# A change to a kernel

A Trainium2 kernel in raw Bass. Each change is traced through the code before it is run; then its result is given, and at the end why.

## The inputs

From the reference program:

~~~python
kernel_name = 'mk_gnn_ffn_d1_gnn_r8_b69f6c'
~~~

The reference program's inputs, by name, type and shape:

~~~text
x: float32 [6250, 256]
src: int32 [106250]
dst: int32 [106250]
edge_attr3_1x1: float32 [106250, 1, 1]
L0_gnn_W: float32 [256, 256]
L0_gnn_w_att_src: float32 [1, 4, 64]
L0_gnn_w_att_dst: float32 [1, 4, 64]
L0_ffn_Wr: float32 [256, 8]
L0_ffn_br: float32 [8]
L0_ffn_W1: float32 [8, 256, 256]
L0_ffn_b1: float32 [8, 256]
L0_ffn_g1: float32 [8, 256]
L0_ffn_be1: float32 [8, 256]
L0_ffn_m1: float32 [8, 256]
L0_ffn_v1: float32 [8, 256]
L0_ffn_W2: float32 [8, 256, 256]
L0_ffn_b2: float32 [8, 256]
L0_ffn_g2: float32 [8, 256]
L0_ffn_be2: float32 [8, 256]
L0_ffn_m2: float32 [8, 256]
L0_ffn_v2: float32 [8, 256]
L0_ffn_Wo: float32 [8, 256, 256]
L0_ffn_bo: float32 [8, 256]
~~~

## The kernel

This version passes the check below. Parts that the changes do not touch are left out, as marked.

~~~python
from contextlib import ExitStack
import concourse.bass as bass
from concourse import mybir
ALU = mybir.AluOpType
ACT = mybir.ActivationFunctionType
AX = mybir.AxisListType
F32 = mybir.dt.float32
I32 = mybir.dt.int32
U32 = mybir.dt.uint32
F32R = mybir.dt.float32r
BF16 = mybir.dt.bfloat16
P = 128
NT = 125
D = 256
KC = D // P
H = 4
# ... lines 17 to 19 left out
TE = 18
# ... lines 21 to 26 left out
BIG = 1e37
TINY = 1e-30
RING = 2
# ... lines 30 to 35 left out
MAXIMA_STEPS = 16
SUMS_STEPS = 16
GATE_STEPS = 3
class Pair:
    def __init__(self, k, off):
        self.k, self.off = k, off
    @property
    def n(self):
        return self.off if isinstance(self.k, int) else self.k * 2 + self.off
    @property
    def half(self):
        return self.off // 2 if isinstance(self.k, int) else self.k + self.off // 2
    @property
    def par(self):
        return self.off % 2
    def begins(self, d):
        return isinstance(self.k, int) and self.off < d
    def within(self, count):
        return not isinstance(self.k, int) or self.off < count
    def __add__(self, d):
        return Pair(self.k, self.off + d)
def over_pairs(eng, lo, hi, body, peel=0, tail=0):
    first, hi = lo, hi - tail
    for n in range(peel):
        if first < hi:
            body(Pair(0, first))
            first += 1
    turns = (hi - first) // 2
    if turns > 0:
        with eng.Fori(0, turns) as k:
            body(Pair(k, first))
            body(Pair(k, first + 1))
# ... lines 68 to 79 stand in the diff
    def __init__(self, eng, sem):
        self.eng, self.sem, self.base, self.count = eng, sem, 0, 0
    def start(self, base):
        self.base, self.count = base, 0
    def did(self, ins):
        ins.then_inc(self.sem, 1)
        self.count += 1
    def settle(self, alone=None):
        self.eng.wait_ge(self.sem, self.base + self.count)
        if alone is not None:
            self.eng.sem_inc(alone, 1)
def gnn_ffn_kernel(nc, x, src, dst, dist, W, att_src, att_dst, Wr, br, W1, b1, g1, be1, m1, v1, W2, b2, g2, be2,
# ... lines 92 to 94 left out
    TILES = N // NT
    NP = TILES // 2
    EB = E // NT
    assert NP * 2 * NT == N and EB * NT == E and TILES + 1 <= P and NP >= 4
    EPAD = (-(E + WIN)) % P
    PADDED = E + WIN + EPAD
    with ExitStack() as ctx:
        def sb(name, shape, dt=F32):
            return ctx.enter_context(nc.sbuf_tensor(name, shape, dt))
        def bank(name):
            return ctx.enter_context(nc.psum_tensor(name, [P, 512], F32))
        def sem(name):
            return ctx.enter_context(nc.semaphore(name))
# ... lines 108 to 111 left out
        ident = sb("ident", [P, P])
# ... lines 113 to 122 left out
        eps_ln = sb("eps_ln", [P, 1])
# ... lines 124 to 137 left out
        gath = sb("gath", [P, RING, 2, TE, ROW])
# ... lines 139 to 144 left out
        src_win = sb("src_win", [P, RING, 2, TE], U32)
        dst_win = sb("dst_win", [P, RING, 2, TE], I32)
        dist_win = sb("dist_win", [P, RING, 2, TE])
        x_res = sb("x_res", [P, RING, 2, D])
# ... lines 149 to 158 left out
        nval = sb("nval", [P, 2, TH])
        nmax = sb("nmax", [P, 2, H])
        zmax = sb("zmax", [P, 2, H])
        edm = sb("edm", [P, 2, 2 * H])
        edm_rest = sb("edm_rest", [P, 2, 2 * H])
        edm_parts = sb("edm_parts", [P, PARTS, 2, 2 * H], BF16)
        z = sb("z", [P, 2 * TE, H])
        lz = sb("lz", [P, 2 * TE, H])
        wgt = sb("wgt", [P, 2 * TE, H])
        rden = sb("rden", [P, 2, H])
        stats = sb("stats", [P, 2, 6])
# ... lines 170 to 175 stand in the diff
        rsub = sb("rsub", [P, 2, EX])
        rexp = sb("rexp", [P, 2, EX])
        rmax = sb("rmax", [P, 2])
        rsum = sb("rsum", [P, 2])
        rinv = sb("rinv", [P, 2])
        gate = sb("gate", [P, RING, 2, EX])
        gate_t = sb("gate_t", [EX, 2, NT])
        h1 = sb("h1", [P, KC, 2, NT])
        h2 = sb("h2", [P, KC, 2, NT])
        bankA, bankB, bankC = bank("bankA"), bank("bankB"), bank("bankC")
        bankE = [bank("bankE0"), bank("bankE1")]
        bankH1, bankH2, bankY = bank("bankH1"), bank("bankH2"), bank("bankY")
        attn_in, small_in, pads_src = sem("attn_in"), sem("small_in"), sem("pads_src")
        weights_in = sem("weights_in")
        consts = sem("consts")
        dve_step = sem("dve_step")
        act_step = sem("act_step")
        fills = sem("fills")
        wx_ready, bn_turned, bn_sum, bn_root, bn_ready = (
            sem("wx_ready"), sem("bn_turned"), sem("bn_sum"), sem("bn_root"), sem("bn_ready"))
        t_x = [sem("t_x0"), sem("t_x1")]
# ... lines 197 to 204 stand in the diff
        win_in = [sem("win_in0"), sem("win_in1")]
        x_in = [sem("x_in0"), sem("x_in1")]
        dst_row_in = sem("dst_row_in")
        rows_in = [sem("rows_in0"), sem("rows_in1")]
        esrc_kept = sem("esrc_kept")
        ends_ready, onehot_kept = sem("ends_ready"), sem("onehot_kept")
        rel_ready, turn_done, turn_kept, seg_done, back_done = (
            sem("rel_ready"), sem("turn_done"), sem("turn_kept"), sem("seg_done"), sem("back_done"))
        onehot_ready, onehotT_ready, nodes_done, edm_ready, edge_done = (
            sem("onehot_ready"), sem("onehotT_ready"), sem("nodes_done"), sem("edm_ready"), sem("edge_done"))
        logit_ready, ex_ready, msg_ready, hi_ready, lo_ready, agg_done = (
# ... lines 216 to 251 left out
        def general(eng, path):
            eng.wait_ge(p_ready, 1)
            flag = eng.value_load(plan_i[0:1, P:P + 1], min_val=0, max_val=2 * P)
            with eng.If(flag > 0):
                path()
        xin = x_res
        xnt = x1
        ft_rows = gath[:, 0, 0, 0:4, :].rearrange("p (r u) c -> p r u c", r=2)
        dst_all = gath[:, 1, 0, :, :].rearrange("p t c -> p (t c)")[:, 0:EB].bitcast(I32)
# ... lines 261 to 268 left out
        J = TILES + 1
# ... lines 270 to 273 left out
        first_dst = sb("first_dst", [P, J])
# ... lines 275 to 277 left out
        block = ctx.enter_context(nc.Block())
        PER_WIN = 16 * 6
        PER_ROWS = 16 * 2 * TE
        @block.sync
        def _(sp):
            sp.dma_start(wx[:, :, 0:D], W.rearrange("(c k) n -> k c n", k=P)).then_inc(attn_in, 16)
            sp.dma_start(att[:, 0, :], att_src.rearrange("a h c -> a (h c)").broadcast_to([P, D])).then_inc(attn_in, 16)
            sp.dma_start(att[:, 1, :], att_dst.rearrange("a h c -> a (h c)").broadcast_to([P, D])).then_inc(attn_in, 16)
            def load_x(g):
                if not g.begins(2):
                    sp.wait_ge(t_norm, g.n * 2 - 2)
# ... lines 289 to 294 stand in the diff
            sp.dma_start(dist_pad[0:E].rearrange("(a b) -> a b", a=NT),
# ... lines 296 to 302 stand in the diff
            sp.wait_ge(pads_src, 16 * 7)
            sp.dma_start(dst_prev[0:NT, :], dst_pad[0:E].rearrange("(a b) -> a b", a=NT)).then_inc(p_in, 16)
            over_pairs(sp, 2, NP, load_x)
            sp.wait_ge(t_stored[0], 16 * ((NP + 1) // 2))
            sp.wait_ge(t_stored[1], 16 * (NP // 2))
            sp.nop().then_inc(table_ready, 1)
            def path():
                sp.sem_inc(res_free, 1)
                with sp.Fori(0, TILES) as j:
                    sp.wait_ge(res_ready, j + 1)
                    sp.dma_start(table2[bass.ds(j * NT, NT), :], gp_res[0:NT, :]).then_inc(res_stored, 16)
# ... lines 314 to 332 left out
            def load_dst_row(g, c):
                if not g.begins(1) or c:
                    sp.wait_ge(onehotT_ready, g.n * 4 + c)
                    sp.sem_inc(passed, 1)
                first = sp.value_load(plan_i[0:1, bass.ds(g.n * 2 + c // 2, 1)], min_val=0, max_val=E)
                sp.dma_start(dst_row[:], dst_pad[bass.ds(first + 1 + (c % 2) * (WIN // 2), WIN // 2)].rearrange("(a t) -> a t", a=1).broadcast_to([P, WIN // 2])
                             ).then_inc(dst_row_in, 16)
            def store(f):
                sp.wait_ge(y_added, f.n * YS + YS)
                sp.sem_inc(passed, 1)
                sp.dma_start(out_pairs[f.n], x1[0:NT, f.par, :, :]).then_inc(out_stored[f.par], 16)
            load_windows(Pair(0, 0))
            load_dst_row(Pair(0, 0), 0)
# ... lines 346 to 352 stand in the diff
                    sp.sem_inc(passed, 1)
                    load_windows(g + 2)
                if f is not None and not f.begins(1):
                    store(f + -1)
                if a is not None:
                    for c in range(1, 4):
                        load_dst_row(a, c)
                if reload:
                    sp.wait_ge(xn_ready, g.n * 2 + 2)
                    sp.sem_inc(passed, 1)
                    load_res(g + 2)
                if a is not None and (a + 1).within(NP):
                    load_dst_row(a + 1, 0)
            over_stages(sp, NP, body, tail=1)
            store(Pair(0, NP - 1))
            sp.wait_ge(out_stored[0], 16 * ((NP + 1) // 2))
            sp.wait_ge(out_stored[1], 16 * (NP // 2))
        @block.gpsimd
        def _(pool):
            pool.memset(ident[:], 1.0).then_inc(consts, 1)
# ... lines 373 to 375 left out
            pool.memset(eps_ln[:], LN_EPS).then_inc(consts, 1)
            pool.wait_ge(consts, 3)
            pool.affine_select(out=ident[:], in_=ident[:], compare_op=ALU.is_equal, fill=0.0, base=0,
# ... lines 379 to 384 left out
            pool.wait_ge(p_block, 1)
            pool.indirect_dma_start(blk[0:J, :], None, dst.rearrange("(a b) -> a b", a=NT),
                                    bass.IndirectOffsetOnAxis(blk_i[0:J, 0:1].bitcast(U32), 0)).then_inc(p_fetched, 16)
            def path():
                pool.wait_ge(table_ready, 1)
                pool.sem_inc(tile_go, 1)
                with pool.Fori(0, TILES) as j:
                    with pool.Fori(0, CH) as i:
                        pool.wait_ge(max_free, j * CH + i + 1)
                        pool.dma_start(gp_src[:], src_pad[bass.ds(i * P, P)].rearrange("(p a) -> p a", a=1).bitcast(U32)).then_inc(max_in, 16)
                        pool.dma_start(gp_dst_row, dst_pad[bass.ds(i * P + 1, P)].rearrange("(a e) -> a e", a=1).broadcast_to([P, P])).then_inc(max_in, 16)
# ... lines 396 to 400 left out
                    with pool.Fori(0, CH) as i:
# ... lines 402 to 405 left out
                        pool.dma_start(gp_dst_row, dst_pad[bass.ds(i * P + 1, P)].rearrange("(a e) -> a e", a=1).broadcast_to([P, P])).then_inc(sum_in, 16)
# ... lines 407 to 415 left out
            def gather(g):
                pool.wait_ge(win_in[g.par], (g.half + 1) * PER_WIN)
                pool.sem_inc(passed, 1)
                for u in range(2):
                    if not g.begins(2):
# ... lines 421 to 426 left out
            over_pairs(pool, 0, NP, gather, peel=2)
        @block.tensor
        def _(pe):
            pe.wait_ge(consts, 9)
            pe.wait_ge(small_in, 16 * 13)
            for l in range(2):
                mm = pe.transpose(bankC[:, l * 80:l * 80 + 80], bn_rows[0:80, l, :], ident[0:80, 0:80])
            mm.then_inc(bn_turned, 1)
            def turn_x(g):
                pe.wait_ge(t_norm, g.n * 2 + 2)
                if not g.begins(1):
                    pe.wait_ge(t_xT, g.n)
                for u in range(2):
                    for c in range(KC):
                        mm = pe.transpose(bankA[:, (u * KC + c) * NT:(u * KC + c + 1) * NT],
                                          xnt[0:NT, g.par, u, c * P:(c + 1) * P], ident[0:NT, 0:NT])
                mm.then_inc(t_turned, 1)
            def project(g):
                pe.wait_ge(t_xT, g.n + 1)
                if not g.begins(1):
                    pe.wait_ge(t_rows, g.n * 2)
                for u in range(2):
                    for c in range(KC):
                        mm = pe.matmul(bankE[u][0:NT, 0:ROWX], xT[:, g.par, c, u, :], wx[:, c, :],
                                       start=(c == 0), stop=(c == KC - 1))
# ... lines 452 to 462 stand in the diff
            pe.matmul(bankH2[0:1, 0:J], startf[0:J, :], ident[0:J, 0:J], start=True, stop=True)
            pe.matmul(bankH2[0:1, P:P + 1], bad1[0:NT, :], ones[0:NT, 0:1], start=True, stop=True).then_inc(p_flag, 1)
            def turn_logits(g):
                pe.wait_ge(rel_ready, g.n + 1)
                pe.wait_ge(esrc_kept, g.n + 1)
                for u in range(2):
                    pe.transpose(bankA[0:TH, u * 2 * P:u * 2 * P + P], esrc[:, u, :], ident[:, :])
                    mm = pe.transpose(bankA[0:TH, u * 2 * P + P:(u + 1) * 2 * P],
                                      rel[:, u, :, :].rearrange("p t h -> p (t h)"), ident[:, :])
                mm.then_inc(turn_done, 1)
            def turn_back(g):
                pe.wait_ge(seg_done, g.n + 1)
                for u in range(2):
                    pe.transpose(bankB[:, (u * 2) * TH:(u * 2 + 1) * TH], scan_end[:, u, :], ident[0:TH, 0:TH])
                    mm = pe.transpose(bankB[:, (u * 2 + 1) * TH:(u * 2 + 2) * TH], change[:, u, 1:P + 1],
                                      ident[0:TH, 0:TH])
# ... lines 479 to 512 left out
            def turn_x1(g):
                pe.wait_ge(xn_ready, g.n * 2 + 2)
                for u in range(2):
                    for c in range(KC):
                        mm = pe.transpose(bankA[:, (c * 2 + u) * NT:(c * 2 + u + 1) * NT],
                                          xn[0:NT, u, c * P:(c + 1) * P], ident[0:NT, 0:NT])
# ... lines 519 to 527 left out
            def turn_gate(f):
                pe.wait_ge(gate_ready, f.n + 1)
                for u in range(2):
                    mm = pe.transpose(bankC[0:EX, u * NT:(u + 1) * NT], gate[0:NT, f.par, u, :], ident[0:NT, 0:NT])
                mm.then_inc(gateT_done, 1)
            def out_bias(f):
                pe.wait_ge(gateT_kept, f.n + 1)
                if not f.begins(1):
# ... lines 536 to 548 left out
            def layer1(f, e, between):
                if e or not f.begins(1):
# ... lines 551 to 553 left out
                layer(w1, e, lambda c: xT[:, f.par, c, :, :].rearrange("p u n -> p (u n)"), bankH1, between).then_inc(h1_done, 1)
            def layer2(f, e, between):
                pe.wait_ge(h1_kept, f.n * EX + e + 1)
                if e or not f.begins(1):
                    pe.wait_ge(h2_kept, f.n * EX + e)
                layer(w2, e, lambda c: h1[:, c, :, :].rearrange("p u n -> p (u n)"), bankH2, between).then_inc(h2_done, 1)
            def layer3(f, e, between):
                pe.wait_ge(h2_kept, f.n * EX + e + 1)
                pe.wait_ge(y_added, f.n * YS + e + 1)
                for u in range(2):
                    for c in range(KC):
                        mm = pe.matmul(bankY[0:NT, u * D:(u + 1) * D], h2[:, c, u, :], wo[:, e * KC + c, :],
                                       start=(c == 0), stop=(c == KC - 1))
                        if u * KC + c < 2 * KC - 1:
                            between()
# ... lines 569 to 575 stand in the diff
                        for _ in range(SMALL_RUN):
                            next(small, None)
                    if f is not None:
                        layer1(f, s, between if s == 7 else nothing)
                        if s == 0:
                            route(f)
                        if s == 1:
                            turn_gate(f)
                        if s == 2:
                            out_bias(f)
                    if a is not None:
                        if s == 2:
                            turn_logits(a)
                        if s == 4:
                            turn_back(a)
                    if f is not None and (s >= 1 or not f.begins(1)):
                        layer2(*before(f, s, 1), between)
                    if g is not None and s == 7:
                        turn_x1(g)
                    if f is not None and (s >= 2 or not f.begins(1)):
                        layer3(*before(f, s, 2), between)
                    for _ in small:
                        pass
                    if g is not None and 2 <= s < 2 + CHUNKS:
                        aggregate(g, s - 2)
            def path():
                with pe.Fori(0, TILES) as j:
                    pe.wait_ge(tile_go, j + 1)
                    pe.sem_inc(passed, 1)
                    with pe.Fori(0, CH) as i:
                        pe.wait_ge(max_rows, i * 16 + 16)
                        for h in range(H):
                            mm = pe.matmul(bankA[0:NT, h * P:(h + 1) * P], gp_rows[:, D + h:D + h + 1].broadcast_to([P, NT]),
                                           ident[:, :], start=True, stop=True)
# ... lines 610 to 617 left out
            over_stages(pe, NP, body)
            last = Pair(0, NP - 1)
            layer2(last, EX - 1, nothing)
            layer3(last, EX - 2, nothing)
            layer3(last, EX - 1, nothing)
        @block.scalar
        def _(act):
            act.dma_start(wr[:], Wr.rearrange("(c k) e -> k c e", k=P)).then_inc(small_in, 16)
            act.dma_start(br_row[:], br.rearrange("(a e) -> a e", a=1)).then_inc(small_in, 16)
            act.dma_start(bo_rows[:], bo).then_inc(small_in, 16)
            for l, params in enumerate(((b1, g1, be1, m1, v1), (b2, g2, be2, m2, v2))):
                for i, prm in enumerate(params):
                    act.dma_start(bn_rows[16 * i:16 * i + 16, l, :], prm.rearrange("e (c k) -> (e c) k", k=P)).then_inc(small_in, 16)
            for buf, dram in ((w1, W1), (w2, W2), (wo, Wo)):
                act.dma_start(buf[:], dram.rearrange("e (c k) n -> k (e c) n", k=P)).then_inc(weights_in, 16)
# ... lines 633 to 639 stand in the diff
                    act.wait_ge(t_ft, g.n * 2 - 2)
                act.activation(xT[:, g.par, :, :, :].rearrange("p c u n -> p u c n"),
                               bankA[:, 0:2 * KC * NT].rearrange("p (u c n) -> p u c n", u=2, c=KC),
                               ACT.Copy).then_inc(t_xT, 1)
            def keep_rows(g):
                act.wait_ge(t_ft, g.n * 2 + 2)
                if not g.begins(2):
                    act.wait_ge(t_stored[g.par], g.half * 16)
                for u in range(2):
                    act.activation(ft_rows[0:NT, g.par, u, :], bankE[u][0:NT, 0:ROW], ACT.Copy).then_inc(act_step, 1)
                    act.activation(edst[0:NT, bass.ds(g.n * 2 + u, 1), :].rearrange("p a h -> p (a h)"),
# ... lines 651 to 654 left out
            root(Pair(0, 0))
            root(Pair(0, 1))
            keep_xT(Pair(0, 0))
# ... lines 658 to 661 left out
            over_pairs(act, 2, NP, turn, peel=2)
            keep_xT(Pair(0, NP - 1))
            keep_rows(Pair(0, NP - 2))
            keep_rows(Pair(0, NP - 1))
            act.wait_ge(bn_sum, 1)
            act.activation(bn_cols[:, :, 4, :], bn_cols[:, :, 4, :], ACT.Sqrt).then_inc(bn_root, 1)
# ... lines 668 to 674 left out
            def keep_onehot(g, c):
                act.wait_ge(onehot_ready, g.n * 2 + c // 2 + 1)
                if c or not g.begins(1):
# ... lines 678 to 680 left out
            def keep_high(g, c):
                act.wait_ge(msg_ready, g.n * CHUNKS + c + 1)
                if c or not g.begins(1):
# ... lines 684 to 689 left out
            def root1(g, u):
                act.wait_ge(var_ready, g.n * 2 + u + 1)
                act.activation(std[0:NT, u:u + 1], mv[0:NT, u, 1:2], ACT.Sqrt, bias=eps_ln[0:NT, :]).then_inc(std_ready, 1)
# ... lines 693 to 701 left out
            def relu(f, e, l, done, target, source):
                act.wait_ge(done, f.n * EX + e + 1)
                kept = h1_kept if l == 0 else h2_kept
                for hc in range(KC):
                    ins = act.activation(target[:, hc, :, :].rearrange("p u n -> p (u n)"),
                                         source[:, hc * 2 * NT:(hc + 1) * 2 * NT], ACT.Relu,
                                         bias=bn_shift[:, l, e * KC + hc:e * KC + hc + 1],
                                         scale=bn_scale[:, l, e * KC + hc:e * KC + hc + 1])
                ins.then_inc(kept, 1)
            def relu1(f, e):
                if e or not f.begins(1):
                    act.wait_ge(h2_done, f.n * EX + e)
                relu(f, e, 0, h1_done, h1, bankH1)
            def relu2(f, e):
# ... lines 716 to 722 stand in the diff
                    if g is not None and s == 1:
                        exp_logits(g)
                    if f is not None:
                        if s == 0:
                            exp_route(f)
                        relu1(f, s)
                        if s == 1:
                            keep_gate(f)
                    if a is not None and s == 2:
                        keep_turned(a)
                    if g is not None and s == 7:
                        keep_x1T(g)
                    if f is not None and (s >= 1 or not f.begins(1)):
                        relu2(*before(f, s, 1))
                    if a is not None and s == 1:
                        keep_esrc(a)
                    if g is not None:
                        if 1 <= s < 1 + CHUNKS:
                            keep_high(g, s - 1)
                        if 2 <= s < 1 + CHUNKS:
                            keep_onehot(g, s - 1)
                        if s == 6:
                            root1(g, 1)
                    if a is not None and s == 7:
                        keep_onehot(a, 0)
# ... lines 748 to 754 left out
            over_stages(act, NP, body)
            relu2(Pair(0, NP - 1), EX - 1)
        @block.vector
        def _(dve):
# ... lines 759 to 763 left out
            own.did(dve.tensor_copy(bound[:], bound_i[:]))
            own.did(dve.memset(change[:], 1.0))
            dve.wait_ge(attn_in, 48)
            for c in range(KC):
                for k in range(2):
                    own.did(dve.tensor_tensor(att_prod, wx[:, c, 0:D], att[:, k, :], ALU.mult))
                    own.settle()
                    ins = dve.tensor_reduce(wx[:, c, D + k * H:D + (k + 1) * H],
                                            att_prod.rearrange("p (h c) -> p h c", h=H), AX.X, ALU.add)
                    if c == KC - 1 and k == 1:
                        ins.then_inc(wx_ready, 1)
# ... lines 775 to 804 stand in the diff
            own.settle()
            own.did(dve.tensor_scalar(blkf[0:J, :], coarse[0:J, :], -1.0, 0.0, ALU.add, ALU.max))
# ... lines 807 to 818 stand in the diff
            own.did(dve.tensor_reduce(bad1[0:NT, :], scr2[0:NT, :], AX.X, ALU.max))
            own.settle()
            dve.nop().then_inc(p_row, 1)
            dve.wait_ge(bn_turned, 1)
            own.did(dve.tensor_copy(bn_cols[:].rearrange("p l k c -> p (l k c)"), bankC[:, 0:2 * 5 * EX * KC]))
            own.settle()
            dve.tensor_scalar(bn_cols[:, :, 4, :], bn_cols[:, :, 4, :], BN_EPS, None, ALU.add).then_inc(bn_sum, 1)
            dve.wait_ge(p_flag, 1)
            own.did(dve.tensor_copy(plan_f[:, 0:J], bankH2[0:1, 0:J]))
            own.did(dve.tensor_copy(plan_f[:, P:P + 1], bankH2[0:1, P:P + 1]))
            own.settle()
            own.did(dve.tensor_tensor(plan_f[:, 2 * P:2 * P + TILES], plan_f[:, 1:J], plan_f[:, 0:TILES], ALU.subtract))
# ... lines 831 to 838 left out
            own.did(dve.tensor_copy(plan_i[:, 0:J], plan_f[:, 0:J]))
            own.did(dve.tensor_copy(plan_i[:, P:P + 1], plan_f[:, P:P + 1]))
            own.settle()
            dve.nop().then_inc(p_ready, 1)
            dve.wait_ge(bn_root, 1)
            own.did(dve.reciprocal(bn_cols[:, :, 4, :], bn_cols[:, :, 4, :]))
            own.did(dve.tensor_tensor(bn_shift[:], bn_cols[:, :, 0, :], bn_cols[:, :, 3, :], ALU.subtract))
            own.settle()
            own.did(dve.tensor_tensor(bn_scale[:], bn_cols[:, :, 1, :], bn_cols[:, :, 4, :], ALU.mult))
            own.settle()
            own.did(dve.tensor_tensor(bn_shift[:], bn_shift[:], bn_scale[:], ALU.mult))
# ... lines 850 to 853 left out
            def path():
# ... lines 855 to 857 left out
                with dve.Fori(0, TILES) as j:
# ... lines 859 to 865 left out
                    with dve.Fori(0, CH) as i:
                        mine.start(tile_base + i * MAX_STEPS + 1)
                        dve.wait_ge(max_in, i * 32 + 32)
                        mine.did(dve.tensor_scalar(gp_away[0:NT], gp_dst_row[0:NT], here, -BIG, ALU.not_equal, ALU.mult))
                        dve.wait_ge(max_spread, j * CH + i + 1)
                        mine.settle()
                        mine.did(dve.tensor_tensor(gp_val[0:NT], bankA[0:NT, 0:H * P].rearrange("n (h e) -> n h e", h=H),
                                                   gp_away[0:NT].unsqueeze(1).broadcast_to([NT, H, P]), ALU.add))
# ... lines 874 to 883 left out
                    mine.did(dve.scalar_tensor_tensor(gp_edm[0:NT, H:2 * H], gp_zmax[0:NT], SLOPE, gp_zmax[0:NT], ALU.mult, ALU.max))
                    mine.settle(alone=passed)
                    with dve.Fori(0, CH) as i:
                        mine.start(tile_base + CH * MAX_STEPS + 3 + i * SUM_STEPS)
                        dve.wait_ge(sum_in, i * 64 + 64)
                        mine.did(dve.tensor_scalar(gp_rel[:], gp_dst[:], base[:, bass.ds(j, 1)], None, ALU.subtract))
# ... lines 890 to 896 left out
                        mine.did(dve.scalar_tensor_tensor(gp_l, gp_z, SLOPE, gp_z, ALU.mult, ALU.max))
                        mine.settle()
                        mine.did(dve.tensor_tensor(gp_l, gp_l, bankB[:, H:2 * H], ALU.subtract))
# ... lines 900 to 902 left out
                        mine.did(dve.tensor_scalar(gp_w, gp_rows[:, D:ROW], gp_dist[:], None, ALU.mult))
                        mine.settle()
                        rows = gp_rows[:, 0:D].rearrange("e (h c) -> e h c", h=H)
                        dve.tensor_tensor(rows, rows, gp_w.unsqueeze(2).broadcast_to([P, H, DH]), ALU.mult).then_inc(sum_msg, 1)
# ... lines 907 to 912 left out
                    mine.did(dve.reciprocal(gp_den[0:NT], gp_den[0:NT]))
# ... lines 914 to 916 left out
                    dve.tensor_tensor(gp_res[0:NT, 0:D].rearrange("n (h c) -> n h c", h=H),
                                      gp_acc[0:NT, 0:D].rearrange("n (h c) -> n h c", h=H),
                                      gp_den[0:NT].unsqueeze(2).broadcast_to([NT, H, DH]), ALU.mult).then_inc(res_ready, 1)
# ... lines 920 to 922 left out
            def shift_dst(g):
                dve.wait_ge(win_in[g.par], (g.half + 1) * PER_WIN)
                for u in range(2):
                    ins = dve.tensor_scalar(rel[:, u, :, :], dst_win[:, g.par, u, :].unsqueeze(2).broadcast_to([P, TE, H]),
                                            base[:, bass.ds(g.n * 2 + u, 1)], None,
                                            ALU.subtract)
                ins.then_inc(rel_ready, 1)
            def segments(g):
# ... lines 931 to 933 left out
                own.did(dve.tensor_scalar(reset[:], change[:, :, 0:P], -BIG, None, ALU.mult))
                own.settle()
                for u in range(2):
                    ins = dve.tensor_tensor_scan(scan[:, u, :], reset[:, u, :], turned[:, u, 0, :], -BIG, ALU.add, ALU.max)
                own.did(ins)
                own.settle()
                dve.tensor_tensor(scan_end[:], scan[:], change[:, :, 1:P + 1], ALU.mult).then_inc(seg_done, 1)
            def in_parts(whole, rest, parts, done):
                own.did(dve.tensor_copy(parts[0], whole))
                own.settle()
                own.did(dve.tensor_tensor(rest, whole, parts[0], ALU.subtract))
# ... lines 945 to 947 left out
                dve.tensor_tensor(parts[2], rest, parts[1], ALU.subtract).then_inc(done, 1)
# ... lines 949 to 953 left out
            def make_onehot(g, u):
                dve.wait_ge(rel_ready, g.n + 1)
                if not g.begins(1):
                    dve.wait_ge(onehot_kept, g.n * CHUNKS - 2 + 2 * u)
                dve.tensor_tensor(onehot_b[:, u, :, :], iota[:].unsqueeze(1).broadcast_to([P, TE, NT]),
                                  rel[:, u, :, 0:1].broadcast_to([P, TE, NT]), ALU.is_equal).then_inc(onehot_ready, 1)
# ... lines 960 to 964 left out
            def node_maxima(g):
# ... lines 966 to 968 left out
                own.did(dve.tensor_scalar(nmask[0:NT], cols[:, :, PARTS * H:NCOL], -1.0, BIG, ALU.add, ALU.mult))
                own.settle()
                own.did(dve.tensor_tensor(flat, cols[:, :, 2 * H:3 * H], nmask[0:NT].broadcast_to([NT, 2 * TE, H]), ALU.add))
# ... lines 972 to 981 left out
                own.did(dve.scalar_tensor_tensor(edm[0:NT, :, H:2 * H], zmax[0:NT], SLOPE, zmax[0:NT], ALU.mult, ALU.max))
                own.settle()
                in_parts(edm[0:NT], edm_rest[0:NT], [edm_parts[0:NT, i] for i in range(PARTS)], edm_ready)
            def logits(g):
# ... lines 986 to 990 left out
                own.did(dve.scalar_tensor_tensor(lz[:], z[:], SLOPE, z[:], ALU.mult, ALU.max))
                own.settle()
                own.did(dve.tensor_tensor(lz[:], lz[:], cols[:, :, 1, :], ALU.subtract))
                own.settle()
                dve.tensor_scalar(lz[:], lz[:], 0.0, None, ALU.min).then_inc(logit_ready, 1)
            def weigh(g):
                dve.wait_ge(ex_ready, g.n + 1)
                own.did(dve.tensor_tensor(wgt[:], gath[:, g.par, :, :, D:ROW].rearrange("p u t h -> p (u t) h"),
                                          dist_win[:, g.par, :, :].rearrange("p u t -> p (u t)").unsqueeze(2).broadcast_to([P, 2 * TE, H]), ALU.mult))
                own.settle()
            def messages(g, c):
                u, cols = c // 2, (c % 2) * TC
                rows = gath[:, g.par, u, cols:cols + TC, 0:D].rearrange("p t (h c) -> p t h c", h=H)
                dve.tensor_tensor(rows, rows, wgt[:, u * TE + cols:u * TE + cols + TC, :].unsqueeze(3).broadcast_to([P, TC, H, DH]),
                                  ALU.mult).then_inc(msg_ready, 1)
            def low_part(g, c):
                dve.wait_ge(hi_ready, g.n * CHUNKS + c + 1)
                whole = gath[:, g.par, c // 2, (c % 2) * TC:(c % 2 + 1) * TC, :]
                dve.tensor_tensor(msg_lo[:], whole, msg_hi[:].bitcast(F32), ALU.subtract).then_inc(lo_ready, 1)
            def residual(g, u):
# ... lines 1011 to 1014 left out
                own.did(dve.reciprocal(rden[0:NT, u, :], rden[0:NT, u, :]))
                own.settle()
                if not g.begins(2):
                    dve.wait_ge(out_stored[g.par], g.half * 16)
                own.did(dve.tensor_tensor(x1[0:NT, g.par, u, :].rearrange("n (h c) -> n h c", h=H),
                                          bankE[u][0:NT, 0:D].rearrange("n (h c) -> n h c", h=H),
                                          rden[0:NT, u, :].unsqueeze(2).broadcast_to([NT, H, DH]), ALU.mult))
# ... lines 1022 to 1024 left out
                own.did(dve.bn_stats(stats[0:NT, u, :], x1[0:NT, g.par, u, :]))
                own.settle(alone=passed)
                dve.bn_aggr(mv[0:NT, u, :], stats[0:NT, u, :]).then_inc(var_ready, 1)
            def norm1(g, u):
                dve.wait_ge(std_ready, g.n * 2 + u + 1)
                own.did(dve.reciprocal(rstd[0:NT, u:u + 1], std[0:NT, u:u + 1]))
                own.settle()
                dve.tensor_scalar(xn[0:NT, u, :], x1[0:NT, g.par, u, :], mv[0:NT, u, 0:1], rstd[0:NT, u:u + 1],
                                  ALU.subtract, ALU.mult).then_inc(xn_ready, 1)
            def gates(f):
# ... lines 1035 to 1038 left out
                dve.tensor_tensor(rsub[0:NT], r, rmax[0:NT, :].unsqueeze(2).broadcast_to([NT, 2, EX]), ALU.subtract
# ... lines 1040 to 1043 left out
                own.did(dve.reciprocal(rinv[0:NT, :], rsum[0:NT, :]))
                own.settle()
                dve.tensor_tensor(gate[0:NT, f.par], rexp[0:NT], rinv[0:NT, :].unsqueeze(2).broadcast_to([NT, 2, EX]), ALU.mult
                                  ).then_inc(gate_ready, 1)
            def add_y(f, k):
                dve.wait_ge(y_done, f.n * YS + k + 1)
                if k:
                    dve.wait_ge(y_added, f.n * YS + k)
                acc = x1[0:NT, f.par, :, :]
                if k == 0:
                    dve.wait_ge(gate_ready, f.n + 1)
                    dve.tensor_tensor(acc.rearrange("n u c -> n (u c)"), bankY[0:NT, :], acc.rearrange("n u c -> n (u c)"),
                                      ALU.add).then_inc(y_added, 1)
                    return
                for u in range(2):
                    ins = dve.scalar_tensor_tensor(acc[:, u, :], bankY[0:NT, u * D:(u + 1) * D], gate[0:NT, f.par, u, k - 1:k],
# ... lines 1060 to 1067 stand in the diff
                    if f is not None and s == 0:
                        gates(f)
                    if g is not None:
                        if s == 1:
                            logits(g)
                            weigh(g)
                        if 1 <= s < 1 + CHUNKS:
                            messages(g, s - 1)
                    if f is not None and s == 2:
                        add_y(f, 0)
                    if g is not None and s == 5:
                        residual(g, 0)
                    if a is not None and s == 5:
                        split_maxima(a)
                    if g is not None and 2 <= s < 2 + CHUNKS:
                        low_part(g, s - 2)
                    if a is not None:
                        if s == 3:
                            segments(a)
                        if s in (3, 4):
                            make_onehot_t(a, s - 3)
                        if s in (5, 6):
                            make_onehot(a, s - 5)
                        if s == 6:
                            make_onehot_t(a, 2)
                    if g is not None:
                        if s == 6:
                            residual(g, 1)
                            norm1(g, 0)
                        if s == 7:
                            norm1(g, 1)
                    if a is not None and s == 7:
                        make_onehot_t(a, 3)
                        node_maxima(a)
                    if f is not None and (s >= 2 or not f.begins(1)):
                        pair, expert = before(f, s, 2)
                        add_y(pair, expert + 1)
                assert own.count == (MAXIMA_STEPS * (a is not None) + SUMS_STEPS * (g is not None)
                                     + GATE_STEPS * (f is not None)), own.count
            over_stages(dve, NP, body)
            add_y(Pair(0, NP - 1), EX - 1)
            add_y(Pair(0, NP - 1), EX)
INS = ["x", "src", "dst", "edge_attr3_1x1", "L0_gnn_W", "L0_gnn_w_att_src", "L0_gnn_w_att_dst", "L0_ffn_Wr", "L0_ffn_br",
# ... lines 1111 to 1125 left out
~~~

## The check

Each version is built for the chip and then run in the instruction-level simulator with its race detector on. The run must end, and the outputs must be finite and agree with the reference within bounds. A version can fail by a data race, a semaphore race, a deadlock, NaN or inf, wrong values, a read of memory that it has not written, or a refusal by the build. The simulator fills memory that was never written with NaN and refuses most reads of bytes that still belong to an earlier tile.

## Change 1, to the kernel above

~~~diff
--- before.py
+++ after.py
@@ -68,12 +68,11 @@
     for n in range(hi - (hi - first) % 2, hi + tail):
         body(Pair(0, n))
 def over_stages(eng, pairs, body, tail=0):
-    body(None, None, Pair(0, 0), (0, 0, 0))
-    body(None, Pair(0, 0), None, (1, 0, 0))
-    body(None, None, Pair(0, 1), (1, 1, 0))
-    over_pairs(eng, 0, pairs - 2, lambda f: body(f, f + 1, f + 2, (f.n + 2, f.n + 1, f.n)), peel=1, tail=tail)
-    body(Pair(0, pairs - 2), Pair(0, pairs - 1), None, (pairs, pairs - 1, pairs - 2))
-    body(Pair(0, pairs - 1), None, None, (pairs, pairs, pairs - 1))
+    body(None, None, Pair(0, 0))
+    body(None, Pair(0, 0), Pair(0, 1))
+    over_pairs(eng, 0, pairs - 2, lambda f: body(f, f + 1, f + 2), peel=1, tail=tail)
+    body(Pair(0, pairs - 2), Pair(0, pairs - 1), None)
+    body(Pair(0, pairs - 1), None, None)
 def before(f, s, steps):
     return (f, s - steps) if s >= steps else (f + -1, s - steps + EX)
 class Chain:
@@ -170,6 +169,8 @@
         mv = sb("mv", [P, 2, 2])
         std = sb("std", [P, 2])
         rstd = sb("rstd", [P, 2])
+        t_mv = sb("t_mv", [P, RING, 2, 2])
+        t_root = sb("t_root", [P, RING, 2])
         xn = sb("xn", [P, 2, D])
         x1 = sb("x1", [P, RING, 2, D])
         xT = sb("xT", [P, RING, KC, 2, NT])
@@ -197,8 +198,8 @@
         t_var, t_std, t_norm, t_turned, t_xT, t_ft, t_rows = (
             sem("t_var"), sem("t_std"), sem("t_norm"), sem("t_turned"), sem("t_xT"), sem("t_ft"), sem("t_rows"))
         t_stored = [sem("t_stored0"), sem("t_stored1")]
-        p_in, p_first, p_coarse, p_block, p_fetched, p_row, p_flag, p_ready = (
-            sem("p_in"), sem("p_first"), sem("p_coarse"), sem("p_block"), sem("p_fetched"), sem("p_row"),
+        p_all, p_in, p_first, p_coarse, p_block, p_fetched, p_row, p_flag, p_ready = (
+            sem("p_all"), sem("p_in"), sem("p_first"), sem("p_coarse"), sem("p_block"), sem("p_fetched"), sem("p_row"),
             sem("p_flag"), sem("p_ready"))
         setup_done = sem("setup_done")
         passed = sem("passed")
@@ -289,6 +290,7 @@
                 sp.dma_start(xin[0:NT, g.par, :, :], x_pairs[g.n]).then_inc(t_x[g.par], 16)
             load_x(Pair(0, 0))
             load_x(Pair(0, 1))
+            sp.dma_start(dst_all[0:NT, :], dst.rearrange("(a b) -> a b", a=NT)).then_inc(p_all, 16)
             sp.wait_ge(fills, 1)
             sp.dma_start(dst_pad[1:1 + E].rearrange("(a b) -> a b", a=NT), dst.rearrange("(a b) -> a b", a=NT)).then_inc(pads_src, 16)
             sp.dma_start(src_pad[0:E].rearrange("(a b) -> a b", a=NT), src.rearrange("(a b) -> a b", a=NT)).then_inc(pads_src, 16)
@@ -296,7 +298,6 @@
                          dist.rearrange("(a b) c d -> a (b c d)", a=NT)).then_inc(pads_src, 16)
             sp.dma_start(src_pad[E:E + WIN].rearrange("(a b) -> a b", a=P), pad_fill[:, 0:TE]).then_inc(pads_src, 16)
             sp.dma_start(dist_pad[E:E + WIN].rearrange("(a b) -> a b", a=P).bitcast(I32), pad_fill[:, 0:TE]).then_inc(pads_src, 16)
-            sp.dma_start(dst_all[0:NT, :], dst.rearrange("(a b) -> a b", a=NT)).then_inc(p_in, 16)
             sp.wait_ge(fills, 2)
             sp.dma_start(dst_pad[1 + E:1 + E + WIN].rearrange("(a b) -> a b", a=P), neg_fill[:, 0:TE]).then_inc(pads_src, 16)
             sp.dma_start(dst_pad[0:1].rearrange("(a b) -> a b", a=1), neg_fill[0:1, 0:1]).then_inc(pads_src, 16)
@@ -346,7 +347,7 @@
             load_windows(Pair(0, 1))
             load_res(Pair(0, 0))
             load_res(Pair(0, 1))
-            def body(f, g, a, done):
+            def body(f, g, a):
                 reload = g is not None and (g + 2).within(NP)
                 if reload:
                     sp.wait_ge(msg_ready, g.n * CHUNKS + 1)
@@ -452,11 +453,11 @@
                     mm.then_inc(t_ft, 1)
             pe.wait_ge(wx_ready, 1)
             turn_x(Pair(0, 0))
-            pe.wait_ge(p_first, 1)
-            pe.matmul(bankH1[0:J, 0:NT], first_dst[0:NT, :], ident[0:NT, 0:NT], start=True, stop=True).then_inc(p_coarse, 1)
             def table_turn(g):
                 turn_x(g)
                 project(g + -1)
+            pe.wait_ge(p_first, 1)
+            pe.matmul(bankH1[0:J, 0:NT], first_dst[0:NT, :], ident[0:NT, 0:NT], start=True, stop=True).then_inc(p_coarse, 1)
             over_pairs(pe, 1, NP, table_turn, peel=1)
             project(Pair(0, NP - 1))
             pe.wait_ge(p_row, 1)
@@ -569,7 +570,7 @@
                 mm.then_inc(y_done, 1)
             def nothing():
                 pass
-            def body(f, g, a, done):
+            def body(f, g, a):
                 for s in range(EX):
                     small = to_nodes(a) if a is not None and s == 7 else to_edges(g) if g is not None and s == 0 else iter(())
                     def between():
@@ -633,7 +634,7 @@
             act.wait_ge(consts, 3)
             def root(g):
                 act.wait_ge(t_var, g.n + 1)
-                act.activation(std[0:NT, :], mv[0:NT, :, 1], ACT.Sqrt, bias=eps_ln[0:NT, :]).then_inc(t_std, 1)
+                act.activation(t_root[0:NT, g.par, :], t_mv[0:NT, g.par, :, 1], ACT.Sqrt, bias=eps_ln[0:NT, :]).then_inc(t_std, 1)
             def keep_xT(g):
                 act.wait_ge(t_turned, g.n + 1)
                 if not g.begins(2):
@@ -716,7 +717,7 @@
                 if e or not f.begins(1):
                     act.wait_ge(y_done, f.n * YS + e + (1 if e else 0))
                 relu(f, e, 1, h2_done, h2, bankH2)
-            def body(f, g, a, done):
+            def body(f, g, a):
                 for s in range(EX):
                     if g is not None and s == 6:
                         root1(g, 0)
@@ -775,30 +776,37 @@
                     else:
                         own.did(ins)
                         own.settle()
-            dve.wait_ge(p_in, 32)
-            dve.tensor_copy(first_dst[0:NT, :], dst_all[0:NT, 0:1].broadcast_to([NT, J])).then_inc(p_first, 1)
             fixed = own.count
-            def norm(g):
-                own.start(fixed + g.n * 2)
+            def moments(g):
+                if not g.begins(1):
+                    dve.wait_ge(t_var, g.n)
                 dve.wait_ge(t_x[g.par], (g.half + 1) * 16)
                 for u in range(2):
                     ins = dve.bn_stats(stats[0:NT, u, :], xin[0:NT, g.par, u, :])
                 own.did(ins)
                 own.settle(alone=passed)
                 for u in range(2):
-                    ins = dve.bn_aggr(mv[0:NT, u, :], stats[0:NT, u, :])
+                    ins = dve.bn_aggr(t_mv[0:NT, g.par, u, :], stats[0:NT, u, :])
                 ins.then_inc(t_var, 1)
+            def norm(g):
                 dve.wait_ge(t_std, g.n + 1)
-                own.did(dve.reciprocal(rstd[0:NT, :], std[0:NT, :]))
+                own.did(dve.reciprocal(t_root[0:NT, g.par, :], t_root[0:NT, g.par, :]))
                 own.settle()
                 if not g.begins(2):
                     dve.wait_ge(t_turned, g.n - 1)
                 for u in range(2):
-                    dve.tensor_scalar(xnt[0:NT, g.par, u, :], xin[0:NT, g.par, u, :], mv[0:NT, u, 0:1],
-                                      rstd[0:NT, u:u + 1], ALU.subtract, ALU.mult).then_inc(t_norm, 1)
-            norm(Pair(0, 0))
-            norm(Pair(0, 1))
-            own.start(fixed + 4)
+                    dve.tensor_scalar(xnt[0:NT, g.par, u, :], xin[0:NT, g.par, u, :], t_mv[0:NT, g.par, u, 0:1],
+                                      t_root[0:NT, g.par, u:u + 1], ALU.subtract, ALU.mult).then_inc(t_norm, 1)
+            def normalise(g):
+                own.start(fixed + g.n * 2 - 1)
+                moments(g)
+                norm(g + -1)
+            own.start(fixed)
+            moments(Pair(0, 0))
+            normalise(Pair(0, 1))
+            dve.wait_ge(p_all, 16)
+            dve.tensor_copy(first_dst[0:NT, :], dst_all[0:NT, 0:1].broadcast_to([NT, J])).then_inc(p_first, 1)
+            own.start(fixed + 3)
             dve.wait_ge(p_coarse, 1)
             own.did(dve.tensor_scalar(scr[0:J, 0:NT], bankH1[0:J, 0:NT], bound[0:J, :], None, ALU.is_lt, ALU.add,
                                       accum_out=coarse[0:J, :]))
@@ -807,12 +815,15 @@
             own.settle()
             dve.tensor_copy(blk_i[0:J, :], blkf[0:J, :]).then_inc(p_block, 1)
             fixed += own.count
-            over_pairs(dve, 2, NP, norm)
+            over_pairs(dve, 2, NP, normalise)
+            own.start(fixed + 2 * NP - 1)
+            norm(Pair(0, NP - 1))
             own.start(fixed + 2 * NP)
             dve.wait_ge(p_fetched, 16)
             own.did(dve.tensor_scalar(scr[0:J, :], blk[0:J, :], bound[0:J, :], None, ALU.is_lt))
             own.settle()
             own.did(dve.tensor_reduce(fine[0:J, :], scr[0:J, :], AX.X, ALU.add))
+            dve.wait_ge(p_in, 16)
             own.did(dve.tensor_tensor(scr2[0:NT, :], dst_prev[0:NT, :], dst_all[0:NT, :], ALU.is_gt))
             own.settle()
             own.did(dve.scalar_tensor_tensor(startf[0:J, :], blkf[0:J, :], float(EB), fine[0:J, :], ALU.mult, ALU.add))
@@ -1060,8 +1071,12 @@
                                                    acc[:, u, :], ALU.mult, ALU.add)
                 ins.then_inc(y_added, 1)
             setup_steps = own.base + own.count
-            def body(f, g, a, done):
-                own.start(setup_steps + done[0] * MAXIMA_STEPS + done[1] * SUMS_STEPS + done[2] * GATE_STEPS)
+            def body(f, g, a):
+                if f is not None:
+                    maxima = f.n + 2 if g is not None else f.n + 1
+                    own.start(setup_steps + maxima * MAXIMA_STEPS + (f.n + 1) * SUMS_STEPS + f.n * GATE_STEPS)
+                else:
+                    own.start(setup_steps + (MAXIMA_STEPS if g is not None else 0))
                 for s in range(EX):
                     if a is not None and s == 0:
                         shift_dst(a)
~~~

### Trace

**Step 1. The hunks.**
1. `over_stages`: the solo trips (g=0) and (a=1) become one trip `body(None, Pair(0, 0), Pair(0, 1))`; the `done` tuple goes.
2. New SBUF `t_mv` [P,2,2,2] and `t_root` [P,2,2], 32 and 16 bytes a partition.
3. New semaphore `p_all`.
4. Sync: the `dst_all` load moves before `wait_ge(fills, 1)` and increments `p_all`, not `p_in`.
5. Body signatures on sync, tensor, scalar and vector.
6. Tensor: `def table_turn` moves above the `p_first` matmul; no instruction moves.
7. Scalar `root`: `mv`/`std` become `t_mv`/`t_root`, by parity.
8. Vector: `norm` splits into `moments` and `norm`, skewed by one pair; `first_dst` moves after them; new chain bases.
9. Vector: `wait_ge(p_in, 16)` before `scr2`.
10. Vector body: bases from `f.n`.

**Step 2. Chain bases in setup.** Can a `settle` wait for the wrong count? Call the first `fixed` F.
- `moments(0)` ends at F+1.
- `normalise(1)` starts at F+2·1−1 = F+1; `moments(1)` and `norm(0)` give F+3.
- `own.start(fixed + 3)` agrees. The coarse section adds K steps, and `fixed` becomes F+K.
- `normalise(2)` starts at F+K+3, the actual value. Each trip adds 2.
- After pair NP−1 the value is F+K+2NP−1, the base before `norm(Pair(0, NP - 1))`, which ends at F+K+2NP, the next `own.start`.

Every base equals the real count.

**Step 3. Pair arithmetic in the loop.** `over_pairs(dve, 2, NP, normalise)` calls with `Pair(k, 2)` and `Pair(k, 3)`. `Pair(k,2) + -1` is `Pair(k,1)`: n = 2k+1, parity 1. At k=0 this is pair 1, yet `begins(2)` is false, so `wait_ge(t_turned, g.n - 1)` waits for 0, which holds at once; nothing has used `x1` slot 1 before. For n=3 it waits for 2, so `turn_x(1)` has finished with slot 1. `moments(Pair(k,2))` at k=0 waits `t_x[0] >= 32`, half = 1: the second load into slot 0.

**Step 4. Hazards on stats, t_mv and t_root.**
- `stats`: `bn_stats` of pair g could overwrite what `bn_aggr` of g−1 reads. `dve.wait_ge(t_var, g.n)` waits for exactly that aggregation.
- `t_mv` slot: `bn_aggr(g)` overwrites pair g−2. Scalar's read of it ended before `norm(g-2)` passed `wait_ge(t_std, (g-2)+1)`. The `tensor_scalar` reads of `norm(g-2)` precede `bn_stats(g)` on the same engine, and the settle on `bn_stats(g)` lies between them and `bn_aggr(g)`. The Trainium skill says the VectorE queue is strict FIFO and that the next operation does not start until the pipe empties; its warning concerns a read after a write, and these are writes after reads.
- `t_root` slot: `root(g)` writes after `t_var >= g+1`, incremented by the last `bn_aggr(g)`. The `tensor_scalar` reads of `norm(g-2)` precede it by two settled `bn_stats`, so they have drained.
- The in-place reciprocal reads `t_root` after `t_std`, and `own.settle()` stands before its readers.

Each new name is written before it is read: `bn_aggr` writes both halves of `t_mv`, and `root` writes both columns of `t_root`, on rows 0:NT. The scalar bias remains SBUF `eps_ln`.

**Step 5. Setup deadlock.** Vector runs moments 0, moments 1, norm 0, `p_all`, `first_dst`, `p_coarse`, then normalise 2.
- Scalar issues root 0 and root 1 before `keep_xT(0)`. Root 1 needs `t_var` 2, which comes before `norm(0)` needs root 0. No cycle.
- Tensor's `turn_x(0)` needs `t_norm` 2, given by `norm(0)`; then it waits for `p_first`, next on vector, and gives `p_coarse`.
- Tensor's `turn_x(1)` needs `t_norm` 4, now given in normalise 2, after coarse. Vector needs from tensor only `p_coarse`, already issued.
- `load_x(2)` waits `t_norm >= 2`, so `moments(2)` can run before `norm(1)`. `load_x(3)` waits for 4, given by `norm(1)` before `moments(3)`.
- Middle pair g: `moments(g)` needs the load that follows `norm(g-2)`; `norm(g-1)` needs root g−1.

The body of `turn` is left out, but its surrounding calls leave pair g's root together with older copies, and those depend on norms issued before `norm(g)`. The cycle question closes on the printed orders.

**Step 6. Moved dst_all load and split semaphores.** `p_all` gets one DMA, 16, and the wait is 16. `p_in` keeps only `dst_prev` among the printed lines, and its wait of 16 stands directly before the reader `scr2`. The vector engine passed `p_all` earlier, so `dst_all` has landed too. `pads_src` still gets seven DMAs: dst, src, dist, two tails, the dst tail and the first element. Does dropping `fills` expose `dst_all`? It lies in gath ring slot 1; `ft_rows` lies in slot 0. What `fills` covers is left out; the printed pad sources are separate names, `pad_fill` and `neg_fill`.

**Step 7. Merged stage.** Does (g=0, a=1) do anything that the steady trip (f, f+1, f+2) does not? Each body runs the same g and a calls, with f removed.
- Sync: `load_windows(2)` needs `msg_ready` 1, from vector s=1. `load_dst_row(1,1)` needs `onehotT_ready` 5, from vector s=3; rows 2 and 3 need 6 and 7, from s=4 and s=6. Then `xn_ready` 2 comes from s=7, before `make_onehot_t(1,3)`, whose row has already been issued.
- Onehots: `make_onehot(1,0)` waits `onehot_kept` 1·4−2 = 2, and u=1 waits 4; scalar keeps (0,1), (0,2), (0,3) at s=2, 3, 4, before vector s=5 and s=6. Order (0,0) in trip one, three here, then (1,0) at s=7 preserves the numbering.
- bankA: `turn_logits(1)` waits `esrc_kept` 2, issued by scalar after `keep_turned(0)`. `turn_x1(0)` waits `xn_ready` 2, whose chain passes scalar's later `keep_high`, after `keep_turned(1)` at s=2.
- Tensor: `small` at s=0 is `to_edges(0)` and at s=7 `to_nodes(1)`; the drain `for _ in small` empties both without `between`.

No printed wait here counts an f event.

**Step 8. Main chain bases.** First trip: base S, adds 16. Merged: S+16, adds 32, ending at S+48. Peel f=0: 2·16+1·16+0 = 48. Middle f=5: 7·16+6·16+15; the previous trip started at 6·16+5·16+12 and added 35, the same. For f=NP−2, maxima = NP and sums NP−1; for f=NP−1 with g None, maxima = NP and sums NP. Both equal the old tuples. The count assertion names a, g and f, all still parameters.

**Step 9. Weighing.** All four `body` callers take three arguments, and one more semaphore and 48 bytes are small. The riskiest new access is scalar's write of `t_root` over a slot that vector read two pairs earlier; `act.wait_ge(t_var, g.n + 1)` closes it, since that increment follows those reads on vector. The remaining doubt lies in left-out lines: what `fills` protects, and the waits in the merged stage. The forecast is a pass.

Verdict before the run: it passes the check (chance of passing: 86 in 100).

### Result

The version passed the check.

## Why change 1 passed

A near version failed with a data race:

~~~text
RaceCondition: Single-core race (core 0)
WRITE(stats) without proper synchronization with prior op READ(stats) which is DVE instruction #16, but this WRITE is only synchronized with DVE instructions through #15.
Prior Instruction I-4891 : DVE BNStatsAggregate out=[dt.float32@t_mv_set:[[8, 125], [1, 2]]] in=[dt.float32@stats_set:[[12, 125], [1, 6]]] 
Current Instruction I-4894 : DVE BNStats wait:S[t_x1]>=16 out=[dt.float32@stats_set:[[12, 125], [1, 6]]] in=[dt.float32@x_res_set+512:[[1024, 125], [1, 256]]] 
~~~

From that version to this one (the hunks that bear on the fault; 6 others are left out):

~~~diff
--- before.py
+++ after.py
@@ -781,4 +779,6 @@
             fixed = own.count
             def moments(g):
+                if not g.begins(1):
+                    dve.wait_ge(t_var, g.n)
                 dve.wait_ge(t_x[g.par], (g.half + 1) * 16)
                 for u in range(2):
~~~

The place that broke in the near version is `stats`. It has no ring, and `moments` now runs for pair 1 directly after pair 0. The old `norm` waited on `t_std` and settled its reciprocal between `bn_aggr` and the next pair's `bn_stats`; the split removes both from between `moments(Pair(0, 0))` and pair 1's `bn_stats`.

`dve.wait_ge(t_var, g.n)` replaces them. For pair 1 it waits for 1, and that increment rides on pair 0's second `bn_aggr`, so both reads are over.

The near version lacks this line. Its message names I-4891, the `bn_aggr` of `stats` into the start of `t_mv`, and I-4894, a `bn_stats` whose only listed wait is `S[t_x1]>=16`. The input offset 512 is slot 1, u=0, so this is pair 1. The writer was synchronized through #15 while the reader is #16. The rule comes from the message: a write after a read on the vector engine needs a wait or an explicit drain covering the reader; program order does not count.

From pair 2 the reciprocal's settle in `norm(g-2)` already lies between, so the line matters most at pair 1. The chip's behaviour without it: not run.

The new chain bases equal the real counts, and the merged trip starts at S+16 and ends at S+48.

The trace in hindsight. The forecast was right. Step 4's first bullet decided it: it asked the `stats` question and closed it with the `t_var` wait.

Step 4 is incomplete in "the next operation does not start until the pipe empties": the Trainium skill does say so, but adds that an operation not held starts earlier. Setting aside its warning because "these are writes after reads" is refuted, for the race detector, by the near run, which raced on exactly that. The `t_mv` slot is still safe through the settle it cites, and `load_x(g)` waits for `norm(g-2)`.

Steps 2, 3 and 8 recount correctly. Step 7's `onehot_kept` values rest on `CHUNKS` being 4, which is not printed; step 5 leaned on the unseen body of `turn`, step 6 on what `fills` covers. The pass settles those doubts for the simulator only.

To carry over. When a per-pair routine is split and skewed on one engine, list each unringed scratch buffer and find the wait between its last reader and next writer on the first trips, because the removed part may have held that wait.
